# A change to a kernel

A Trainium2 kernel in raw Bass. Each change is traced through the code before it is run; then its result is given, and at the end why.

## The kernel

This version passes the check below. Parts that the changes do not touch are left out, as marked.

~~~python
from contextlib import ExitStack
import numpy as np
import concourse.bass as bass
from concourse import mybir
F32 = mybir.dt.float32
I32 = mybir.dt.int32
U32 = mybir.dt.uint32
BF16 = mybir.dt.bfloat16
F16 = mybir.dt.float16
ALU = mybir.AluOpType
ACT = mybir.ActivationFunctionType
AX_X = mybir.AxisListType.X
P = 128
B, S, D = 4, 256, 256
CTX = 128
T = B * S
TILES = T // P
# ... lines 18 to 22 left out
TWO_PI = 2.0 * np.pi
SIN_SCALE = float(np.float32(TWO_PI * (1 - 2e-7)))
ROUND = 1.5 * 2.0 ** 23
# ... lines 26 to 29 left out
class Order:
    def __init__(self, sem):
        self.sem, self.made, self.turn = sem, 0, None
    def mark(self, ins):
        self.made += 1
        ins.then_inc(self.sem, 1)
    def wait(self, eng):
        eng.wait_ge(self.sem, self.made if self.turn is None else self.turn + self.made)
    def link(self, eng, ins):
        self.mark(ins)
        self.wait(eng)
class Machine:
# ... lines 42 to 51 left out
        self.psum = ctx.enter_context(nc.psum_tensor("psum", [P, 4 * PAIR], F32))
# ... lines 53 to 60 left out
        self.dve_order = Order(self.sem("dve_order"))
# ... lines 62 to 64 left out
    def sb(self, name, shape, dt=F32):
        return self.ctx.enter_context(self.nc.sbuf_tensor(name, shape, dt))
    def sem(self, name):
# ... lines 68 to 70 left out
        assert self.stage_sems <= STAGE_SEMS
# ... lines 72 to 74 left out
    def weight(self, group, name, shape):
# ... lines 76 to 92 left out
def norm_vector(m, dve, n, meanwhile=None):
    nc, o = m.nc, m.dve_order
    for half in range(2):
# ... lines 96 to 98 left out
        for t in tiles:
            dve.wait_ge(o.sem, o.made - len(tiles) + 1 + t - tiles[0])
# ... lines 101 to 104 left out
    for t in range(TILES):
        if t % (TILES // 2) == 0:
            dve.wait_ge(m.rstd_ready, 2 * n + 1 + t // (TILES // 2))
        nc.vector.tensor_scalar(m.h[:, t, :], m.resid[:, t, :], m.moments[:, t, 0:1], m.rstd[:, 1, t:t + 1],
                                ALU.subtract, ALU.mult).then_inc(m.h_ready, 1)
# ... lines 110 to 192 left out
def linear_attention(m, n, j):
# ... lines 194 to 203 left out
    with nc.Block(name="l0_attn") as block:
# ... lines 205 to 223 left out
        def _(act):
            norm_scalar(m, act, j)
            for c in range(KD):
                for i, x in enumerate("qk"):
# ... lines 228 to 231 left out
                    nc.scalar.activation(e[i][:], jobs.pair(name), ACT.Exp).then_inc(phi_in, 1)
                    nc.scalar.activation(r[i][:], jobs.pair(name), ACT.Relu).then_inc(jobs.empty(name), 1)
        @block.vector
        def _(dve):
# ... lines 236 to 238 left out
            for c in range(KD):
# ... lines 240 to 243 left out
                o.wait(dve)
# ... lines 245 to 251 left out
                o.wait(dve)
                for i in range(2):
                    o.mark(nc.vector.tensor_tensor(sums[i][:], e[0][:], sums[i][:], ALU.mult))
                o.wait(dve)
# ... lines 256 to 259 left out
def state_space(m, layer, n):
# ... lines 261 to 278 left out
    SLOTS = 4
    bc = [m.sb(g + f"bc{i}", [P, 2, T]) for i in range(SLOTS)]
    scratch = nc.dram_tensor(g + "scratch", (X_DBL, T), F32).ap()
# ... lines 282 to 290 left out
    with nc.Block(name=g + "block") as block:
        @block.sync
        def _(sp):
# ... lines 294 to 299 left out
            with sp.Fori(1, GROUPS) as i:
                for s in range(SLOTS):
                    sp.wait_ge(read_ready, (i * SLOTS + s - SLOTS + 2) * KD)
                    src = rows[bass.ds(i * SLOTS + s, 1)].rearrange("o a t -> (o a) t")
                    sp.dma_start(bc[s][:], src.partition_broadcast(P)).then_inc(bc_in[s], 16)
        @block.gpsimd
        def _(pool):
# ... lines 307 to 314 left out
            o.wait(pool)
# ... lines 316 to 329 left out
        def _(pe):
# ... lines 331 to 369 left out
            for q in range(2):
                for b in range(2 * q, 2 * q + 2):
                    for lh in range(2):
                        for c in range(KD):
                            at = q * PAIR + (2 * (b % 2) + lh) * D + c * P
                            src = conv[:, c, b * S + lh * P:b * S + (lh + 1) * P]
# ... lines 376 to 378 left out
        def _(act):
# ... lines 380 to 399 left out
            m.act_order.wait(act)
            for c in range(KD):
                nc.scalar.activation(t_sq[:, c, :], t_sq[:, c, :], ACT.Exp, scale=-1.0).then_inc(act_dt, 1)
# ... lines 403 to 415 left out
        def _(dve):
            o = m.dve_order
            dve.sem_inc(scanned, KD)
            dve.sem_inc(read_ready, KD)
# ... lines 420 to 444 left out
            dve.sem_inc(summed, KD)
# ... lines 446 to 472 left out
    times(p, 2.0, relu, ALU.mult, ALU.add, out=delta).then_inc(delta_ready, 1)
ROUTED_BY = 9
GROUP = 4
# ... lines 476 to 484 left out
def experts(m, n, j, tag, routed, top, rows, chunks, ahead, shared=0, normalize=False, floor=None):
    nc = m.nc
    E = routed
    R = routed + (1 if shared else 0)
    K = top
    F = rows * chunks
    PAD = 8 - top
    BLOCKS = -(-((K * T + E * (P - 1)) // P) // GROUP) * GROUP
    GROUPS = BLOCKS // GROUP
# ... lines 494 to 500 stand in the diff
    combine = sb(tag + "combine", [P, TILES, E])
    probs = sb(tag + "probs", [P, TILES, routed + PAD])
# ... lines 503 to 524 stand in the diff
    block16, lane16 = (sb(tag + s, [P, K, TILES], F16) for s in ("block16", "lane16"))
    number16 = sb(tag + "number16", [P, TILES], F16)
    lane_hot = ring("lane_hot", [P, P, TILES], 2, F16)
    block_hot = ring("block_hot", [P, BLOCKS, TILES], 2, F16)
    token_of = sb(tag + "token_of", [P, BLOCKS + 2], U32)
    token_now = ring("token_now", [P, 2], 2, U32)
    open_gate = sb(tag + "open_gate", [P, TILES]) if shared else None
    shared_y = ring("shared_y", [P, D], 2) if shared else None
    up = ring("up", [P, F], 2) if shared else None
# ... lines 534 to 538 left out
    shared_place = lambda e: ahead - shared + e
# ... lines 540 to 546 left out
    y_rows = nc.dram_tensor(tag + "y_rows", (BLOCKS * P, D), F32).ap()
    y_groups = y_rows.rearrange("(g b p) d -> g b p d", b=GROUP, p=P)
    bank = lambda i: m.psum[:, i * 512:(i + 1) * 512]
    logits = bank(4)[:, 0:TILES * R].rearrange("p (t e) -> p t e", e=R)
    rank = bank(5)[:, 0:TILES * E]
    counts = bank(6)[:, 0:E]
    owner_row = bank(6)[:, 0:P]
    table = bank(4)[:, 0:BLOCKS]
    xT_ps = [bank(i)[:, 0:D].rearrange("p (k t) -> p k t", t=P) for i in (0, 1)]
    in_ps = [bank(i)[:, 0:2 * F] for i in (2, 3)]
    gT_ps = [bank(i)[0:rows, 0:chunks * P].rearrange("p (c t) -> p c t", t=P) for i in (4, 5)]
    y_ps = [bank(i)[:, 0:D] for i in (6, 7)]
    (routed_ready, less_max, exps, shared_ready, goes_ready, counted, owner_ready, owners_filled, lists_ready,
     lanes_ready, tokens_ready, tabled, table_ready, h_stored, token_ready, x_turned, xT_ready,
     in_done, silu_done, gate_done, g_turned, gT_ready, down_done, y_ready, filled, may_gather, may_load,
     accumulated) = (
        sem(s) for s in ("logits", "less_max", "exps", "shared", "goes", "counted", "owner", "owners_filled",
                         "lists", "lanes", "tokens", "tabled", "table", "h_stored", "token", "x_turned",
                         "xT", "in_done", "silu", "gate", "g_turned", "gT", "down_done", "y", "filled",
                         "may_gather", "may_load", "accumulated"))
    in_loaded, down_loaded, y_stored = (
        [sem(f"{s}{i}") for i in range(GROUP)] for s in ("in_loaded", "down_loaded", "y_stored"))
    x_loaded, back_loaded = m.gather_sems[tag]
    UNITS = shared * TILES
    if shared:
        assert shared == GROUP
        s_in_ps = [bank(i)[:, 0:2 * F] for i in (0, 1)]
        s_gT_ps = bank(2)[0:rows, 0:chunks * P].rearrange("p (c t) -> p c t", t=P)
        s_y_ps = [bank(i)[:, 0:D] for i in (3, 7)]
        s_in, s_silu, s_gate, s_turned, s_gT, s_down, s_weighed, s_added = (
            sem(s) for s in ("s_in", "s_silu", "s_gate", "s_turned", "s_gT", "s_down", "s_weighed", "s_added"))
    EARLIER = 16 if shared else 0
    def source(name, e):
        return m.dram[tag + name][bass.ds(e, 1)].rearrange("o p x -> (o p) x")
    def shared_tensor(pe, u):
        if u < UNITS:
            t, e = divmod(u, shared)
# ... lines 584 to 591 left out
        if 1 <= u <= UNITS:
# ... lines 593 to 596 left out
            for c in range(chunks):
                ins = nc.tensor.transpose(s_gT_ps[:, c, :], gated[v % 2][:, c * rows:(c + 1) * rows], m.ident[:])
            ins.then_inc(s_turned, 1)
        if u >= 2:
            t, e = divmod(u - 2, shared)
# ... lines 602 to 606 left out
            for c in range(chunks):
                ins = nc.tensor.matmul(s_y_ps[t % 2], lhsT=gatedT[u % 2][:, c, :], rhs=w_down[:, shared_place(e), c, :],
                                       start=(e == 0 and c == 0), stop=(e == shared - 1 and c == chunks - 1))
            ins.then_inc(s_down, 1)
    def shared_scalar(act):
        act.wait_ge(shared_ready, 1)
        for u in range(UNITS + 3):
# ... lines 614 to 624 left out
            if u >= shared and u % shared == 2:
                t = u // shared - 1
                act.wait_ge(s_down, (t + 1) * shared)
# ... lines 628 to 643 left out
    def group_count(eng):
        eng.wait_ge(lists_ready, 2)
        return eng.value_load(more_turns[0:1, 0:1], min_val=0, max_val=GROUPS - FEWEST) + FEWEST
    with nc.Block(name=tag + "block") as block:
        @block.sync
        def _(sp):
            for e in range(shared):
                at = shared_place(e)
                sp.dma_start(w_in[:, at, :, :].rearrange("p c x -> p (c x)"), source("w_in", routed + e)).then_inc(in_loaded[e], 16)
                sp.dma_start(w_down[:, at, :, :].rearrange("p c x -> p (c x)"), source("w_down", routed + e)).then_inc(
                    down_loaded[e], 16)
            def fetch(base, s, first, e):
                for w, name, used, loaded in ((w_in, "w_in", in_done, in_loaded), (w_down, "w_down", down_done, down_loaded)):
                    if first and shared and base + s >= ahead - shared:
                        sp.wait_ge(s_in if w is w_in else s_down, UNITS - shared + s + 1)
                    if not first:
                        sp.wait_ge(used, base + (s - ahead + 1))
                        sp.sem_inc(may_load, 1)
                    if not first or base or shared:
                        sp.wait_ge(loaded[s], base * (16 // GROUP) + (16 if shared else 0))
                    sp.sem_inc(may_load, 1)
# ... lines 665 to 683 left out
        def _(pool):
            norm_gpsimd(m, pool, n)
            m.wait_weights(pool, "routing")
            if shared:
# ... lines 688 to 692 left out
            def next_tokens(i, s, first):
                half = (s + 1) // 2 % 2
                if half == 0 or not first:
                    for k in range(2):
                        pool.wait_ge(x_loaded[2 * half + k], i * 16 + (16 if half == 0 else 0))
                        pool.sem_inc(may_gather, 1)
                nc.gpsimd.tensor_copy(token_now[half][:], token_of[:, bass.ds(i * GROUP + s + 1, 2)]).then_inc(token_ready, 1)
            def gather(i, s, first):
                pool.wait_ge(token_ready, i * 2 + (1 + (s + 1) // 2 if s % 2 == 0 else (s + 1) // 2))
                pool.sem_inc(may_gather, 1)
                if not first:
                    pool.wait_ge(x_turned, i * GROUP + (s - GROUP + 1))
                    pool.sem_inc(may_gather, 1)
# ... lines 706 to 715 left out
            for s in range(GROUP):
                pool.wait_ge(y_stored[s], groups * 16 + 16)
                pool.sem_inc(may_gather, 1)
            for q in range(K * TILES):
                t, c = divmod(q, K)
                if q >= BACKS:
                    pool.wait_ge(accumulated, q - BACKS + 1)
# ... lines 723 to 726 left out
        def _(pe):
            norm_tensor(m, pe, n)
            m.wait_weights(pe, tag)
            for t in range(TILES):
                if t % 4 == 0:
                    wait_hT(m, pe, j, half=t // 4)
                for k in range(KD):
                    ins = nc.tensor.matmul(logits[:, t, :], lhsT=m.hT[:, k, t * P:(t + 1) * P], rhs=router[:, k, :],
                                           start=(k == 0), stop=(k == KD - 1))
            ins.then_inc(routed_ready, 1)
# ... lines 737 to 753 stand in the diff
                    ins = nc.tensor.matmul(table, lhsT=lane_hot[c % 2][:, :, t], rhs=block_hot[c % 2][:, :, t],
                                           start=(c + t == 0), stop=(c == K - 1 and t == TILES - 1))
                ins.then_inc(tabled, 1)
# ... lines 757 to 763 stand in the diff
                    list_tokens(u - ROUTED_BY - 14)
            if shared:
# ... lines 766 to 773 stand in the diff
            def step(base, s, first, last):
                turn = lambda d: base * (16 // GROUP) + ((s - d) // GROUP + 1) * 16 + (EARLIER if d else 0)
                if not last:
                    pe.wait_ge(x_loaded[s % GROUP], turn(0))
                    if not first or s >= 2:
                        pe.wait_ge(xT_ready, base + (s - 1))
                    for k in range(KD):
                        ins = nc.tensor.transpose(xT_ps[s % 2][:, k, :], x[s % GROUP][:, k * P:(k + 1) * P], m.ident[:])
# ... lines 782 to 792 left out
                if (not first or s >= 2) and (not last or s < 2):
# ... lines 794 to 797 left out
                    for c in range(chunks):
                        ins = nc.tensor.transpose(gT_ps[d % 2][:, c, :], gated[d % 2][:, c * rows:(c + 1) * rows],
                                                  m.ident[:])
# ... lines 801 to 808 left out
                        ins = nc.tensor.matmul(y_ps[d % 2], lhsT=gatedT[d % 2][:, c, :], rhs=w_down[:, bass.ds(place(base + d), 1), c, :].rearrange("p o x -> p (o x)"),
                                               start=(c == 0), stop=(c == chunks - 1))
                    ins.then_inc(down_done, 1)
            by_steps(pe, groups, step, 3)
        @block.scalar
        def _(act):
# ... lines 815 to 826 stand in the diff
            act.wait_ge(filled, (GROUPS - FEWEST) * 16)
            def step(base, s, first, last):
                if not last:
                    act.wait_ge(x_turned, base + (s + 1))
                    if not first or s >= 2:
                        act.wait_ge(in_done, base + (s - 1))
# ... lines 833 to 839 left out
                if not first:
                    d = s - 4
                    act.wait_ge(y_ready, base + (d + 2))
                    dst = y_rows.rearrange("(b p) d -> b p d", p=P)[bass.ds(base + d, 1)].rearrange("o p d -> (o p) d")
                    act.dma_start(dst, y[d % GROUP][:]).then_inc(y_stored[d % GROUP], 16)
            by_steps(act, groups, step, 4)
# ... lines 846 to 928 stand in the diff
            o.mark(nc.vector.tensor_copy(block16[:], block_of[:]))
            o.link(dve, nc.vector.scalar_tensor_tensor(out=lane16[:], in0=block_of[:], scalar=-float(P), in1=slot[:],
                                                       op0=ALU.mult, op1=ALU.add))
            for c in range(K):
                if c >= 2:
                    dve.wait_ge(tabled, c - 1)
                o.mark(nc.vector.tensor_tensor(block_hot[c % 2][:], counting[:, 0:BLOCKS, :],
                                               block16[:, c, :].unsqueeze(1).to_broadcast([P, BLOCKS, TILES]), ALU.is_equal))
                nc.vector.tensor_tensor(lane_hot[c % 2][:], counting[:], lane16[:, c, :].unsqueeze(1).to_broadcast([P, P, TILES]),
                                        ALU.is_equal).then_inc(lanes_ready, 1)
                dve.wait_ge(o.sem, o.made)
# ... lines 940 to 948 stand in the diff
                if (not first or s >= 2) and (not last or s < 2):
                    d = s - 2
                    dve.wait_ge(g_turned, base + (d + 1))
                    if not first or d >= 2:
                        dve.wait_ge(down_done, base + (d - 1))
                    nc.vector.tensor_copy(gatedT[d % 2][:], gT_ps[d % 2]).then_inc(gT_ready, 1)
# ... lines 955 to 967 left out
            by_steps(dve, groups, step, 3)
            if normalize:
                o.link(dve, nc.vector.tensor_reduce(row[:], combine[:, :, 0:routed], AX_X, ALU.add))
                if floor is not None:
                    o.link(dve, nc.vector.tensor_scalar(row[:], row[:], floor, None, ALU.max))
# ... lines 973 to 979 stand in the diff
                if c:
                    dve.wait_ge(accumulated, q)
                nc.vector.scalar_tensor_tensor(
                    out=m.resid[:, t, :], in0=back[q % BACKS], scalar=weight[:, c, t:t + 1], in1=m.resid[:, t, :],
                    op0=ALU.mult, op1=ALU.add).then_inc(accumulated, 1)
def rotate(m, dve, jobs, name, swapped, cos, sin, tmp, out, bias=(None, None)):
    nc, o = m.nc, m.dve_order
    for x, table, t, b in ((name, cos, tmp[0], bias[0]), (swapped, sin, tmp[1], bias[1])):
        jobs.wait_filled(dve, x)
        src = jobs.pair(x).rearrange("p (b s) -> p b s", s=S)
        if b is None:
            ins = nc.vector.tensor_tensor(t, src, table, ALU.mult)
        else:
            ins = nc.vector.scalar_tensor_tensor(out=t, in0=src, scalar=b, in1=table, op0=ALU.add, op1=ALU.mult)
# ... lines 994 to 996 left out
class Attention:
    LAG = 16
    BLOCK = 8
# ... lines 1000 to 1003 left out
    ONES = float(np.array([0x3F803F80], np.uint32).view(np.float32)[0])
    def __init__(self, m, tag, heads, causal):
# ... lines 1006 to 1018 left out
        sb, sem = m.sb, lambda s: m.sem(tag + s)
# ... lines 1020 to 1034 left out
        self.ident = sb(tag + "ident", [P, P], BF16)
        if causal:
            self.after = sb(tag + "after", [P, P], BF16)
        (self.rot_ready, self.high, self.residue_ready, self.middle, self.split, self.ones_ready, self.v_ones,
         self.v_ready, self.ident_ready, self.turn_filled, self.turn_emptied, self.neg_ready, self.scored, self.exp_done,
         self.mixed_filled, self.mixed_ready, self.inv_ready,
         self.whole_ready) = (
            sem(s) for s in ("rot_ready", "high", "residue", "middle", "split", "ones", "v_ones", "v_ready", "ident",
# ... lines 1043 to 1048 left out
        self.slots = [x for s in range(self.n + 40) for x in self.slots_of(s)]
    def slots_of(self, s):
        n, blocks = self.n, self.n // self.BLOCK
# ... lines 1052 to 1062 left out
    def slot(self, kind, i):
# ... lines 1064 to 1078 left out
    def rest_vector(self, dve, i, scale):
# ... lines 1080 to 1083 left out
        nc.vector.scalar_tensor_tensor(out=self.residue[i % 2], in0=x, scalar=scale, in1=parts[:, 0, :], op0=ALU.mult,
                                       op1=ALU.subtract).then_inc(self.residue_ready, 1)
    def low(self, eng, ops, i, made):
        parts = self.parts[i]
        eng.wait_ge(self.middle, i + 1)
        ops.tensor_tensor(parts[:, 2, :], self.residue[i % 2], parts[:, 1, :], ALU.subtract).then_inc(made, 1)
# ... lines 1090 to 1099 left out
    def sync(self, sp):
        for span in range(len(self.SPANS)):
            for i, (x, c) in enumerate(self.order):
# ... lines 1103 to 1105 left out
                made = ((self.high, i + 1), (self.middle, i + 1), (self.last_split, 1) if last else (self.split, i + 1))
                for part in range(3):
                    if span == 0:
                        sp.wait_ge(*made[part])
                    self.load(sp, span, i, part)
    def gpsimd(self, pool, n, meanwhile):
# ... lines 1112 to 1117 left out
        for k in range(self.n // self.BLOCK):
# ... lines 1119 to 1123 left out
            else:
                pool.wait_ge(self.turn_emptied, self.slot("max", k * self.BLOCK + self.BLOCK - 1) + 1)
            if k >= 2:
                pool.wait_ge(self.turn_filled, self.slot("neg", k - 2) + 1)
            x = neg[:, 0:2, :].rearrange("p q (h c) -> p q c h", c=self.sides)
            rest = self.neg_rest[:].rearrange("p q (c h) -> p q c h", c=self.sides)
# ... lines 1130 to 1132 left out
            nc.gpsimd.tensor_tensor(parts[:, :, :, 2, :], rest, parts[:, :, :, 1, :], ALU.subtract).then_inc(self.neg_ready, 1)
            pool.wait_ge(self.neg_ready, k + 1)
            b, _, tile, _ = self.head(k * self.BLOCK)
            pool.wait_ge(self.turn_emptied, self.slot("neg", k) + 1)
            for c in range(self.sides):
                rows = self.neg_rows[k % 2][c * 3 * self.per:(c + 1) * 3 * self.per, :]
                dst = self.packed["q"][64 * c + self.rows:64 * c + self.rows + 3, tile:tile + self.per, b * S:(b + 1) * S]
                pool.dma_start(dst, rows).then_inc(self.neg_loaded[k % 2], 16)
    def tensor(self, pe, before_last):
# ... lines 1142 to 1216 left out
        def back(k):
            pe.wait_ge(self.mixed_ready, 2 * k + 2)
            out = room("out", k)
            for qt in range(2):
                for half in range(2):
                    at = qt * S + half * P
                    src = self.mixed[(2 * k + half) % 4][:, qt * P:(qt + 1) * P]
                    ins = nc.tensor.transpose(out[:, at:at + P], src, m.ident[:])
            ins.then_inc(self.turn_filled, 1)
        def features(b):
            pe.wait_ge(self.turn_emptied, self.slot("out", (b + 1) * self.heads // self.BLOCK - 1) + 1)
# ... lines 1228 to 1249 left out
    def scalar(self, act):
        nc, n = self.m.nc, self.n
        for s in range(n + 40):
            i = s - self.LAG
            if 0 <= i < n:
# ... lines 1255 to 1257 left out
                nc.scalar.activation(self.prob[i % 8][:, 0:self.keys], self.bank(3 + i % 3)[:, 0:self.keys],
                                     ACT.Exp).then_inc(self.exp_done, 1)
            quad = (s - 24) // 4
            if s % 4 == 0 and 0 <= quad < n // self.QUAD:
                act.wait_ge(self.mixed_filled, quad + 1)
                if quad >= 4:
                    act.wait_ge(self.turn_filled, self.slot("out", (quad - 4) // 2) + 1)
                nc.scalar.activation(self.mixed[quad % 4], self.bank(6 + quad % 2)[:, 0:S],
                                     ACT.Copy).then_inc(self.mixed_ready, 1)
    def vector(self, dve, before_last):
        nc, n, hd = self.m.nc, self.n, self.hd
        last = ("outT", B - 1)
        for s in range(n + 40):
            for kind, i in self.slots_of(s):
# ... lines 1272 to 1287 left out
                elif kind == "out":
                    src = bank.rearrange("p (q h w) -> p q h w", q=2, w=32)
                    if i:
                        dve.wait_ge(self.turn_emptied, self.slot("out", i - 1) + 1)
                    nc.vector.reciprocal(self.inv[:], src[:, :, :, hd]).then_inc(self.inv_ready, 1)
                    dve.wait_ge(self.inv_ready, i + 1)
                    b, h = divmod(i * self.BLOCK, self.heads)
                    dst = self.out[:, 2 * b:2 * b + 2, h * hd:(h + self.BLOCK) * hd].rearrange("p q (h d) -> p q h d", d=hd)
                    ins = nc.vector.tensor_tensor(dst, src[:, :, :, 0:hd],
                                                  self.inv[:].unsqueeze(3).to_broadcast([P, 2, self.BLOCK, hd]), ALU.mult)
                else:
                    dst = self.m.hT[:, :, i * S:(i + 1) * S]
# ... lines 1300 to 1305 left out
def softmax_attention(m, n, j, tag, heads, causal):
# ... lines 1307 to 1315 left out
    ends = Jobs(m, tag + "end", 2, [("out0", "vector"), ("out1", "vector")])
    own = a.tmp if self_attn else [m.sb(tag + f"tmp{i}", [P, T])[:] for i in range(2)]
# ... lines 1318 to 1320 left out
    else:
        turns = [m.sb(tag + f"turns{i}", [P, T]) for i in range(2)]
# ... lines 1323 to 1325 left out
        angle_filled, turns_ready, table_ready, biased = (m.sem(tag + s) for s in ("angle", "turns", "table", "biased"))
    with nc.Block(name=tag + "block") as block:
# ... lines 1328 to 1341 left out
        def _(pe):
# ... lines 1343 to 1362 left out
            src = m.hT if self_attn else m.ctxT[:].unsqueeze(1)
# ... lines 1364 to 1367 left out
            def out(name, batches):
                pe.wait_ge(a.turn_emptied, a.slot("outT", batches - 1) + 1)
# ... lines 1370 to 1378 left out
        def _(act):
            if not self_attn:
                act.wait_ge(turns_ready, 2)
                for i in range(2):
                    nc.scalar.activation(turns[i][:], turns[i][:], ACT.Sin, scale=SIN_SCALE).then_inc(table_ready, 1)
# ... lines 1384 to 1387 left out
            for q in range(2):
                name = f"v{q}"
                jobs.wait_filled(act, name)
                src = jobs.pair(name).rearrange("p (t h d) -> p t h d", t=4, d=a.hd)
                dst = a.v[:, 4 * q:4 * q + 4, 0:a.width].rearrange("p t (h w) -> p t h w", w=a.stride)[:, :, :, 0:a.hd]
                nc.scalar.activation(dst, src, ACT.Copy).then_inc(jobs.empty(name), 1)
            act.wait_ge(jobs.emptied["scalar"], 2)
            act.sem_inc(a.v_ready, 2)
            a.scalar(act)
        @block.vector
        def _(dve):
            o = m.dve_order
            def angles():
# ... lines 1401 to 1403 left out
                o.wait(dve)
                for i in range(2):
                    o.mark(nc.vector.tensor_scalar(whole[i], turns[i][:], ROUND, -ROUND, ALU.add, ALU.add))
                o.wait(dve)
                for i in range(2):
                    nc.vector.tensor_tensor(turns[i][:], turns[i][:], whole[i], ALU.subtract).then_inc(turns_ready, 1)
# ... lines 1410 to 1413 left out
            nc.vector.tensor_copy(a.ident[:], m.ident[:]).then_inc(a.ident_ready, 1)
            if not self_attn:
                dve.wait_ge(table_ready, 2)
            def turn(i):
# ... lines 1418 to 1421 left out
                dve.sem_inc(a.rot_ready, 1)
# ... lines 1423 to 1430 left out
            def add(name):
                q = ends.at(name)
                ends.wait_filled(dve, name)
                r = m.resid[:, 4 * q:4 * q + 4, :]
                nc.vector.tensor_tensor(r, ends.pair(name).rearrange("p (t d) -> p t d", d=D), r,
                                        ALU.add).then_inc(ends.empty(name), 1)
# ... lines 1437 to 1442 left out
def feature_attention(m, n, j):
# ... lines 1444 to 1446 left out
    HPC, HD = 8, 16
# ... lines 1448 to 1460 left out
    weight = [m.pair(3)[:, 0:HPC * HPC].rearrange("p (k q) -> p k q", q=HPC), m.sb(tag + "weight1", [P, HPC, HPC])[:]]
    att = m.sb(tag + "att", [P, TILES, D])
    (rotated, turns_ready, feats_ready, v_ready, pair_done, weight_done, value_done, att_done) = (
        m.sem(tag + s) for s in ("rotated", "turns", "feats", "v_ready", "pair", "weight", "value", "att"))
    def head_products(eng, ops, c, t, step, done):
        if step == 0:
            q = feats[f"q{c}"][:, t * P:(t + 1) * P].rearrange("p (h f) -> p h f", f=HD)
            k = feats["k0"][:, t * P:(t + 1) * P].rearrange("p (h f) -> p h f", f=HD)
            ops.tensor_tensor(pair_prod[c][:], q.unsqueeze(1).to_broadcast([P, HPC, HPC, HD]),
                              k.unsqueeze(2).to_broadcast([P, HPC, HPC, HD]), ALU.mult).then_inc(done, 1)
# ... lines 1471 to 1477 left out
    scratch = nc.dram_tensor(tag + "scratch", (B, 2 * HPC, S, HD), F32).ap()
    with nc.Block(name=tag + "block") as block:
        @block.sync
        def _(sp):
            for t in range(TILES):
                sp.wait_ge(att_done, 2 * t + 2)
                dst = scratch[t // 2, :, t % 2 * P:(t % 2 + 1) * P, :].rearrange("h s d -> s h d")
                sp.dma_start(dst, att[:, t, :].rearrange("p (h d) -> p h d", d=HD)).then_inc(stored[t // 2], 16)
# ... lines 1486 to 1556 left out
        def _(dve):
# ... lines 1558 to 1569 left out
            nc.vector.tensor_tensor(v[:], jobs.pair("v").rearrange("p (t d) -> p t d", d=P),
                                    w("v_b")[:].unsqueeze(1).to_broadcast([P, TILES, P]), ALU.add).then_inc(jobs.empty("v"), 1)
# ... lines 1572 to 1574 left out
            flat = norm[:].rearrange("p a t h -> p (a t h)")
# ... lines 1576 to 1744 left out
def mx_scale(ops, x, scale):
    n = x.shape[-1] // MX_BLOCK
    blocks = x.rearrange("p (b e) -> p b e", e=MX_BLOCK)
    return ops.tensor_tensor(blocks, blocks, scale.unsqueeze(2).to_broadcast([P, n, MX_BLOCK]), ALU.mult)
def mx_round(m, eng, ops, o, x, work, scale, inv, scaled=True):
    nc = m.nc
    blocks = lambda a: a.rearrange("p (b e) -> p b e", e=MX_BLOCK)
    n = x.shape[-1] // MX_BLOCK
    spread = lambda a: a.unsqueeze(2).to_broadcast([P, n, MX_BLOCK])
    o.link(eng, nc.vector.tensor_reduce(scale, blocks(x), AX_X, ALU.max, apply_absolute_value=True))
# ... lines 1755 to 1760 left out
    ins = ops.tensor_tensor(x, x, work, ALU.subtract)
# ... lines 1762 to 1765 left out
def mx_feed_forward(m, n, j):
# ... lines 1767 to 1769 left out
    INNER = 1024
# ... lines 1771 to 1787 left out
    with nc.Block(name=tag + "block") as block:
# ... lines 1789 to 1799 left out
        def _(pe):
            def turn_weight(i):
# ... lines 1802 to 1805 left out
                for k in range(2):
                    for f in range(KI):
                        if x == "down":
                            chunk, part = 4 * k + f // 2, f % 2
                            src = natural[x][:, part * INNER + chunk * P:part * INNER + (chunk + 1) * P]
                        else:
                            src = natural[x][:, f * D + k * P:f * D + (k + 1) * P]
# ... lines 1813 to 1860 left out
        def _(act):
            def copy_weight(i):
                for k in range(2):
                    act.wait_ge(w_turned, 2 * i + k + 1)
                    dst = (gateT[:, k, :], upT[:, k, :],
# ... lines 1866 to 1926 left out
    m.ident = m.w["ident"]
# ... lines 1928 to 2014 left out
def constants():
# ... lines 2016 to 2040 left out
    turns = freq[which] / TWO_PI * np.where(by_feature % 2, 1, -1)
# ... lines 2042 to 2063 left out
    both = lambda a, order: rows_to_chunks(np.concatenate([a, a[:, order]], axis=1))
# ... lines 2065 to 2130 left out
~~~

## The check

Each version is built for the chip and then run in the instruction-level simulator with its race detector on. The run must end, and the outputs must be finite and agree with the reference within bounds. A version can fail by a data race, a semaphore race, a deadlock, NaN or inf, wrong values, a read of memory that it has not written, or a refusal by the build. The simulator fills memory that was never written with NaN and refuses most reads of bytes that still belong to an earlier tile.

## Change 1, to the kernel above

~~~diff
--- before.py
+++ after.py
@@ -494,7 +494,9 @@
     OWN = E if E <= ahead else E - GROUP
     RUNNING = max(OWN, ahead)
     FEWEST = max(K * T // P, E, RUNNING + GROUP) // GROUP
-    GONE = -2.0
+    GONE, NONE = -3e38, -2e38
+    CHOSEN = float(1 << 14)
+    assert (BLOCKS + TILES) * P < CHOSEN
     sb, sem = m.sb, lambda s: m.sem(tag + s)
     router, iota, token = m.w[tag + "router"], m.w["iota"], m.w["token"]
     ring = lambda name, shape, count, dt=F32: [sb(tag + f"{name}{i}", shape, dt) for i in range(count)]
@@ -503,22 +505,19 @@
     rest = sb(tag + "rest", [P, TILES, routed + PAD])
     best = sb(tag + "best", [P, TILES, 8])
     row = sb(tag + "row", [P, TILES])
-    goes = sb(tag + "goes", [P, TILES, E])
-    before = sb(tag + "before", [P, TILES + 1, E])
-    number = sb(tag + "number", [P, TILES, E])
+    goes = sb(tag + "goes", [P, TILES, E], BF16)
+    tops = sb(tag + "tops", [P, TILES, 8])
+    earlier16, ones16, chosen16, owners_diag = (
+        sb(tag + s, [P, P], BF16) for s in ("earlier16", "ones16", "chosen16", "owners_diag"))
     slots = sb(tag + "slots", [P, TILES, E])
     picked = [sb(tag + f"picked{i}", [P, TILES, E]) for i in range(2)]
-    over = sb(tag + "over", [P, E, TILES])
     blocks, ends, starts = (sb(tag + s, [P, E]) for s in ("blocks", "ends", "starts"))
-    limits = sb(tag + "limits", [P, TILES])
-    earlier = sb(tag + "earlier", [P, TILES])
     turns = sb(tag + "turns", [P, GROUPS])
     slot, weight, block_of = (sb(tag + s, [P, K, TILES]) for s in ("slot", "weight", "block_of"))
     slot_index = sb(tag + "slot_index", [P, K, TILES], U32)
     own = sb(tag + "own", [P, 1])
     first_slots = sb(tag + "first_slots", [P, E])
     owner, groups_f = sb(tag + "owner", [P, 1]), sb(tag + "groups_f", [P, 1])
-    owners_diag = sb(tag + "owners_diag", [P, P])
     owners = sb(tag + "owners", [1, P], I32)
     more_turns = sb(tag + "more_turns", [1, 1], I32)
     counting = sb(tag + "counting", [P, P, TILES], F16)
@@ -737,17 +736,22 @@
             m.wait_weights(pe, "routing")
             def count():
                 pe.wait_ge(goes_ready, 1)
-                nc.tensor.matmul(rank, lhsT=m.w["earlier"][:], rhs=goes[:].rearrange("p t e -> p (t e)"),
-                                 start=True, stop=False)
-                nc.tensor.matmul(rank, lhsT=m.w["ones"][:], rhs=before[:, 0:TILES, :].rearrange("p t e -> p (t e)"),
-                                 start=False, stop=True)
-                nc.tensor.matmul(counts, lhsT=m.w["ones"][:], rhs=before[:, TILES, :], start=True,
-                                 stop=True).then_inc(counted, 1)
+                for t in range(TILES):
+                    ins = nc.tensor.matmul(counts, lhsT=ones16[:], rhs=goes[:, t, :], start=(t == 0), stop=(t == TILES - 1))
+                ins.then_inc(counted, 1)
+                flat = goes[:].rearrange("p t e -> p (t e)")
+                nc.tensor.matmul(rank, lhsT=earlier16[:], rhs=flat, start=True, stop=False)
+                for t in range(TILES - 1):
+                    nc.tensor.matmul(rank[:, (t + 1) * E:].rearrange("p (t e) -> p t e", e=E), lhsT=ones16[:],
+                                     rhs=goes[:, t, :].unsqueeze(1).to_broadcast([P, TILES - 1 - t, E]), start=False, stop=False)
+                nc.tensor.matmul(rank, lhsT=chosen16[:], rhs=flat, start=False, stop=True).then_inc(counted, 1)
             def list_owners():
                 pe.wait_ge(owner_ready, 1)
-                nc.tensor.matmul(owner_row, lhsT=m.w["ones"][:], rhs=owners_diag[:], start=True,
+                nc.tensor.matmul(owner_row, lhsT=ones16[:], rhs=owners_diag[:], start=True,
                                  stop=True).then_inc(owners_filled, 1)
             def list_tokens(c):
+                if shared and c == 0:
+                    pe.wait_ge(shared_ready, 1)
                 pe.wait_ge(lanes_ready, c + 1)
                 pe.wait_ge(tokens_ready, c + 1)
                 for t in range(TILES):
@@ -757,7 +761,7 @@
             for u in range(UNITS + 2 if shared else 0):
                 if u == ROUTED_BY:
                     count()
-                if u == ROUTED_BY + 4:
+                if u == ROUTED_BY + 15:
                     list_owners()
                 shared_tensor(pe, u)
                 if ROUTED_BY + 14 <= u < ROUTED_BY + 14 + K:
@@ -766,8 +770,9 @@
                 pe.wait_ge(s_weighed, TILES)
             else:
                 count()
+                list_tokens(0)
                 list_owners()
-                for c in range(K):
+                for c in range(1, K):
                     list_tokens(c)
             groups = group_count(pe)
             pe.wait_ge(table_ready, 1)
@@ -815,12 +820,13 @@
             norm_scalar(m, act, j)
             act.wait_ge(m.h_ready, TILES * (n + 1))
             act.dma_start(h_rows.rearrange("(t p) d -> p t d", p=P), m.h[:]).then_inc(h_stored, 16)
-            act.wait_ge(less_max, 1)
-            nc.scalar.activation(probs[:, :, 0:routed], probs[:, :, 0:routed], ACT.Exp).then_inc(exps, 1)
             if shared:
+                act.wait_ge(routed_ready, 1)
                 gate = logits[:, :, routed:R].rearrange("p t o -> p (t o)")
                 nc.scalar.activation(open_gate[:], gate, ACT.Sigmoid).then_inc(shared_ready, 1)
                 shared_scalar(act)
+            act.wait_ge(less_max, 1)
+            nc.scalar.activation(probs[:, :, 0:routed], probs[:, :, 0:routed], ACT.Exp).then_inc(exps, 1)
             for s in range(GROUP):
                 act.sem_inc(y_stored[s], 16)
             groups = group_count(act)
@@ -846,83 +852,51 @@
         @block.vector
         def _(dve):
             o = m.dve_order
-            def pick(src, dst):
-                for c in range(K):
-                    o.mark(nc.vector.scalar_tensor_tensor(out=picked[c % 2][:], in0=number[:], scalar=float(c + 1),
-                                                          in1=src[:], op0=ALU.is_equal, op1=ALU.mult))
-                    if c:
-                        dve.wait_ge(o.sem, o.made - 1)
-                        o.mark(nc.vector.tensor_reduce(dst[:, c - 1, :], picked[(c - 1) % 2][:], AX_X, ALU.add))
-                        o.wait(dve)
-                o.wait(dve)
-                o.link(dve, nc.vector.tensor_reduce(dst[:, K - 1, :], picked[(K - 1) % 2][:], AX_X, ALU.add))
             norm_vector(m, dve, n)
             m.wait_weights(dve, "routing")
             m.wait_weights(dve, "consts")
-            o.mark(nc.vector.memset(probs[:, :, routed:], -1.0))
-            o.mark(nc.vector.memset(before[:, 0, :], 0.0))
+            o.mark(nc.vector.memset(probs[:, :, routed:], NONE))
             o.mark(nc.vector.memset(token_of[:, BLOCKS:], 0.0))
             o.mark(nc.vector.tensor_copy(counting[:], iota[:].unsqueeze(2).to_broadcast([P, P, TILES])))
             o.mark(nc.vector.tensor_copy(number16[:], token[:]))
-            o.mark(nc.vector.tensor_scalar(limits[:], iota[:, 0:TILES], 1.0, float(P), ALU.add, ALU.mult))
+            o.mark(nc.vector.tensor_copy(earlier16[:], m.w["earlier"][:]))
+            o.mark(nc.vector.tensor_copy(ones16[:], m.w["ones"][:]))
+            o.mark(nc.vector.tensor_scalar(chosen16[:], m.ident[:], CHOSEN, None, ALU.mult))
             o.mark(nc.vector.tensor_scalar(first_slots[:], iota[:, 0:E], float(P), None, ALU.mult))
             o.mark(nc.vector.scalar_tensor_tensor(out=own[:], in0=token[:, 0:1], scalar=float(E), in1=token[:, 0:1],
                                                   op0=ALU.is_lt, op1=ALU.mult))
-            o.mark(nc.vector.tensor_scalar(earlier[:], iota[:, 0:TILES], float(K), None, ALU.mult))
             o.mark(nc.vector.tensor_scalar(turns[:], iota[:, 0:GROUPS], float(GROUP), None, ALU.mult))
             dve.wait_ge(routed_ready, 1)
-            o.link(dve, nc.vector.tensor_reduce(row[:], logits[:, :, 0:routed], AX_X, ALU.max))
-            nc.vector.tensor_tensor(probs[:, :, 0:routed], logits[:, :, 0:routed],
-                                    row[:].unsqueeze(2).to_broadcast([P, TILES, routed]), ALU.subtract).then_inc(less_max, 1)
-            dve.wait_ge(exps, 1)
-            o.link(dve, nc.vector.tensor_reduce(row[:], probs[:, :, 0:routed], AX_X, ALU.add))
-            o.link(dve, nc.vector.reciprocal(row[:], row[:]))
-            o.link(dve, nc.vector.tensor_tensor(probs[:, :, 0:routed], probs[:, :, 0:routed],
-                                                row[:].unsqueeze(2).to_broadcast([P, TILES, routed]), ALU.mult))
+            o.link(dve, nc.vector.tensor_copy(probs[:, :, 0:routed], logits[:, :, 0:routed]))
             for t in range(TILES):
                 o.mark(nc.vector.max(best[:, t, :], probs[:, t, :]))
             o.wait(dve)
-            o.link(dve, nc.vector.memset(best[:, :, top:], -1.0))
+            o.mark(nc.vector.tensor_copy(row[:], best[:, :, 0]))
+            o.link(dve, nc.vector.memset(best[:, :, top:], NONE))
             for t in range(TILES):
                 o.mark(nc.vector.match_replace(out=rest[:, t, :], in_to_replace=best[:, t, :], in_values=probs[:, t, :],
                                                imm_value=GONE))
             o.wait(dve)
-            o.link(dve, nc.vector.tensor_scalar(goes[:, :, 0:routed], rest[:, :, 0:routed], GONE, None, ALU.is_equal))
-            for t in range(TILES):
-                o.link(dve, nc.vector.tensor_tensor(before[:, t + 1, :], before[:, t, :], goes[:, t, :], ALU.add))
-            dve.sem_inc(goes_ready, 1)
-            o.link(dve, nc.vector.tensor_tensor(combine[:, :, 0:routed], probs[:, :, 0:routed], goes[:, :, 0:routed],
-                                                ALU.mult))
-            flat = lambda a: a[:].rearrange("p t e -> p (t e)")
-            o.link(dve, nc.vector.tensor_tensor_scan(flat(number), flat(goes), flat(goes), 0.0, ALU.add, ALU.max))
-            o.link(dve, nc.vector.tensor_tensor(number[:], number[:], earlier[:].unsqueeze(2).to_broadcast([P, TILES, E]),
-                                                ALU.subtract))
-            o.link(dve, nc.vector.tensor_tensor(number[:], number[:], goes[:], ALU.mult))
+            nc.vector.tensor_scalar(goes[:], rest[:, :, 0:routed], GONE, None, ALU.is_equal).then_inc(goes_ready, 1)
             dve.wait_ge(counted, 1)
-            o.link(dve, nc.vector.tensor_tensor(over[:], counts.unsqueeze(2).to_broadcast([P, E, TILES]),
-                                                limits[:].unsqueeze(1).to_broadcast([P, E, TILES]), ALU.is_gt))
-            o.link(dve, nc.vector.tensor_reduce(blocks[:], over[:], AX_X, ALU.add))
+            o.link(dve, nc.vector.tensor_scalar(blocks[:], counts, 1.0 / P, -(P + 1) / (2.0 * P), ALU.mult, ALU.add))
+            o.link(dve, nc.vector.tensor_scalar(blocks[:], blocks[:], ROUND, None, ALU.add))
+            o.link(dve, nc.vector.tensor_scalar(blocks[:], blocks[:], ROUND, 0.0, ALU.subtract, ALU.max))
             o.link(dve, nc.vector.tensor_tensor_scan(ends[:], blocks[:], blocks[:], float(E), ALU.add, ALU.max))
-            o.link(dve, nc.vector.tensor_scalar(starts[:], ends[:], token[:, 0:1], None, ALU.is_le))
-            o.link(dve, nc.vector.tensor_reduce(owner[:], starts[:], AX_X, ALU.add))
-            o.link(dve, nc.vector.tensor_scalar(owner[:], owner[:], own[:, 0:1], float(E - 1), ALU.add, ALU.min))
-            nc.vector.tensor_scalar(owners_diag[:], m.ident[:], owner[:, 0:1], None, ALU.mult).then_inc(owner_ready, 1)
-            o.link(dve, nc.vector.tensor_scalar(turns[:], turns[:], ends[:, E - 1:E], None, ALU.is_lt))
-            o.link(dve, nc.vector.tensor_reduce(groups_f[:], turns[:], AX_X, ALU.add))
-            o.link(dve, nc.vector.tensor_scalar(more_turns[:, 0:1], groups_f[0:1, :], float(FEWEST), 0.0, ALU.subtract, ALU.max))
-            dve.sem_inc(lists_ready, 1)
-            dve.wait_ge(owners_filled, 1)
-            nc.vector.tensor_copy(owners[:], owner_row[0:1, :]).then_inc(lists_ready, 1)
             o.link(dve, nc.vector.tensor_tensor(starts[:], ends[:], blocks[:], ALU.subtract))
             o.link(dve, nc.vector.tensor_tensor(starts[:], starts[:], iota[:, 0:E], ALU.subtract))
             o.link(dve, nc.vector.tensor_scalar(starts[:], starts[:], 1.0, float(P), ALU.subtract, ALU.mult))
+            dve.wait_ge(counted, 2)
             ranks = rank.rearrange("p (t e) -> p t e", e=E)
             o.mark(nc.vector.tensor_tensor(slots[:], ranks, first_slots[:].unsqueeze(1).to_broadcast([P, TILES, E]), ALU.add))
-            o.link(dve, nc.vector.scalar_tensor_tensor(out=picked[0][:], in0=ranks, scalar=float(P - 1),
+            o.link(dve, nc.vector.scalar_tensor_tensor(out=picked[0][:], in0=ranks, scalar=CHOSEN + P - 1,
                                                        in1=starts[:].unsqueeze(1).to_broadcast([P, TILES, E]),
                                                        op0=ALU.is_gt, op1=ALU.mult))
             o.link(dve, nc.vector.tensor_tensor(slots[:], slots[:], picked[0][:], ALU.add))
-            pick(slots, slot)
+            for t in range(TILES):
+                o.mark(nc.vector.max(tops[:, t, :], slots[:, t, :]))
+            o.wait(dve)
+            o.link(dve, nc.vector.tensor_scalar(slot[:], tops[:, :, 0:K].rearrange("p t k -> p k t"), CHOSEN, None, ALU.subtract))
             o.link(dve, nc.vector.tensor_scalar(block_of[:], slot[:], 1.0 / P, -(P - 1) / (2.0 * P), ALU.mult, ALU.add))
             o.link(dve, nc.vector.tensor_scalar(block_of[:], block_of[:], ROUND, None, ALU.add))
             o.link(dve, nc.vector.tensor_scalar(block_of[:], block_of[:], ROUND, None, ALU.subtract))
@@ -940,9 +914,28 @@
                 nc.vector.tensor_tensor(block_hot[c % 2][:], block_hot[c % 2][:],
                                         number16[:].unsqueeze(1).to_broadcast([P, BLOCKS, TILES]), ALU.mult).then_inc(
                                             tokens_ready, 1)
+                if c == 0:
+                    o.link(dve, nc.vector.tensor_scalar(starts[:], ends[:], token[:, 0:1], None, ALU.is_le))
+                    o.link(dve, nc.vector.tensor_reduce(owner[:], starts[:], AX_X, ALU.add))
+                    o.link(dve, nc.vector.tensor_scalar(owner[:], owner[:], own[:, 0:1], float(E - 1), ALU.add, ALU.min))
+                    nc.vector.tensor_scalar(owners_diag[:], m.ident[:], owner[:, 0:1], None, ALU.mult).then_inc(owner_ready, 1)
+                    o.link(dve, nc.vector.tensor_scalar(turns[:], turns[:], ends[:, E - 1:E], None, ALU.is_lt))
+                    o.link(dve, nc.vector.tensor_reduce(groups_f[:], turns[:], AX_X, ALU.add))
+                    nc.vector.tensor_scalar(more_turns[:, 0:1], groups_f[0:1, :], float(FEWEST), 0.0, ALU.subtract,
+                                            ALU.max).then_inc(lists_ready, 1)
+            dve.wait_ge(owners_filled, 1)
+            nc.vector.tensor_copy(owners[:], owner_row[0:1, :]).then_inc(lists_ready, 1)
             dve.wait_ge(tabled, K)
             nc.vector.tensor_copy(token_of[:, 0:BLOCKS], table).then_inc(table_ready, 1)
             o.link(dve, nc.vector.tensor_copy(slot_index[:], slot[:]))
+            nc.vector.tensor_tensor(probs[:, :, 0:routed], probs[:, :, 0:routed],
+                                    row[:].unsqueeze(2).to_broadcast([P, TILES, routed]), ALU.subtract).then_inc(less_max, 1)
+            dve.wait_ge(exps, 1)
+            o.link(dve, nc.vector.tensor_reduce(row[:], probs[:, :, 0:routed], AX_X, ALU.add))
+            o.link(dve, nc.vector.reciprocal(row[:], row[:]))
+            o.link(dve, nc.vector.tensor_tensor(probs[:, :, 0:routed], probs[:, :, 0:routed],
+                                                row[:].unsqueeze(2).to_broadcast([P, TILES, routed]), ALU.mult))
+            o.link(dve, nc.vector.tensor_tensor(combine[:], probs[:, :, 0:routed], goes[:], ALU.mult))
             groups = group_count(dve)
             dve.sem_inc(y_ready, 1)
             def step(base, s, first, last):
@@ -973,7 +966,12 @@
                 o.link(dve, nc.vector.reciprocal(row[:], row[:]))
                 o.link(dve, nc.vector.tensor_tensor(combine[:, :, 0:routed], combine[:, :, 0:routed],
                                                     row[:].unsqueeze(2).to_broadcast([P, TILES, routed]), ALU.mult))
-            pick(combine, weight)
+            for c in range(K):
+                place_of = tops[:, :, c:c + 1].to_broadcast([P, TILES, E])
+                o.link(dve, nc.vector.tensor_tensor(picked[c % 2][:], slots[:], place_of, ALU.is_equal))
+                o.link(dve, nc.vector.tensor_tensor(picked[c % 2][:], picked[c % 2][:], combine[:], ALU.mult))
+                o.mark(nc.vector.tensor_reduce(weight[:, c, :], picked[c % 2][:], AX_X, ALU.add))
+            o.wait(dve)
             for q in range(K * TILES):
                 t, c = divmod(q, K)
                 dve.wait_ge(back_loaded[q % BACKS], q // BACKS * 16 + 16)
~~~

### Trace

1. The hunks in order.
 - Constants: GONE -3e38, NONE -2e38, CHOSEN 16384, with an assert.
 - Tiles: `goes` becomes BF16; `tops`, `earlier16`, `ones16`, `chosen16` are new; `owners_diag` becomes BF16; `before`, `number`, `over`, `limits`, `earlier` go.
 - PE `count()`: bank 6 first, bank 5 second, `counted` now reaches 2. `list_owners` uses BF16. `list_tokens(0)` waits on `shared_ready`.
 - PE order: `list_owners` moves from u=13 to u=24; without shared experts it follows `list_tokens(0)`.
 - ACT: the gate waits on `routed_ready`; Exp moves behind `shared_scalar`.
 - DVE: selection works on logits, `slots` is sorted with `max`, owner work moves into c==0, softmax comes after the table.
 - DVE tail: `pick` becomes an equality with `tops`.

2. Are the removed names still read? `before`, `number`, `over`, `limits` and the SBUF `earlier` occur only in removed lines; `m.w["earlier"]` is a weight. DVE waits for "routing" and "consts" before copying it. Space: the new rows cost 256 + 768 bytes, and `owners_diag` gives back 256. The removed tiles and narrower `goes` give back 116E + 64. For E of at least 8 this is no growth.

3. Does selection keep K experts? `probs` gets logits in 0:routed and NONE in the 8-K padding columns. `max` yields eight values. The first is copied to `row`, and columns from K up become NONE. `match_replace` turns K real entries and the 8-K pads into GONE. NONE and GONE are distinct finite fp32 values, so `is_equal` gives exact 0 and 1 in `goes`. The row copy reads column 0 while the memset writes from `top`, so they do not overlap. Softmax is monotone, so logits choose the same experts.

4. Are the BF16 matrices ready for PE? The writes of `earlier16`, `ones16` and `chosen16` carry `o.mark`. The later `o.link` on the logits copy waits for every mark before `goes` is issued, and PE waits on `goes_ready`. 16384 is a power of two, exact in BF16; owner values are small integers. Both operands of each new matmul are BF16.

5. PSUM flags in `count()`. Bank 6: t=0 start=True, t=1..6 accumulate, t=7 stop. Bank 5: the `earlier16` matmul covers all TILES*E columns with start=True, setting every bit.
 - t=0 adds tile 0 to columns from E, seven copies.
 - t=3 writes from 4E, four copies.
 - t=6 writes from 7E, one copy.
 - The final `chosen16` matmul covers everything with start=False.
 Each slice has (7-t)*E columns, matching the broadcast `[P, TILES - 1 - t, E]`. All writes are on PE in order, so rank is earlier lanes plus earlier tiles plus 16384 where chosen.

6. Do `blocks` agree with the old threshold count? The value rounded is count/128 - 129/256. Count 0 gives -0.504, rounded to -1, then max 0. Count 128 gives 0.496, so 0. Count 129 gives 0.504, so 1. Count 256 gives 1.496, so 1. These match ceil(count/128)-1 clipped at 0. The ROUND addition is written to fp32 before the subtraction, and each step is linked.

7. Slots. A chosen entry of rank r gives 16384 + r + 128e; overflow applies when r > 127 because the threshold is CHOSEN+127. An unchosen entry is at most 1023 + 128(E-1), below 16384 by the assert, and gets no overflow. So the K largest are exactly the chosen, all distinct. Order by c becomes descending slot, but `slot` and the tail's `weight` both use `tops`, so pairs stay consistent. Sums below 2^24 are exact. `max` needs a row of eight or more; E is not printed, and the Trainium skill gives no minimum length. `tops` has eight columns, all written.

8. Rank and count reads. DVE reads bank 6 after `counted` 1 while PE writes bank 5: separate banks. DVE reads bank 5 only after `counted` 2. `owner_row` overwrites bank 6 after `owner_ready`, behind the linked read of `counts`. Both `counted` increments come from PE in order, so no wait has mixed sources.

9. Does PE deadlock with DVE when shared? UNITS is 32. u=9 runs `count()`. u=23 runs `list_tokens(0)`, needing `lanes_ready` 1 and `tokens_ready` 1. u=24 waits on `owner_ready`, which DVE raises inside c==0 before any wait on `tabled`. DVE at c=2 wants `tabled` 1, already due at u=23. `owners_filled` is waited on only after the loop. The unshared order `list_tokens(0)`, `list_owners`, rest fits the same sequence.

10. Does Exp, now late, close a cycle? ACT finishes `shared_scalar` and then waits on `less_max`. DVE raises that after `tabled` K. The printed DVE list work needs nothing from `exps`, so PE's list work can complete. `shared_scalar` and Pool's shared lines are partly left out; the printed ones wait on `shared_ready` and `s_down`. DVE then waits on `exps`, which follows. No cycle is printed.

11. Bank 4. PE writes `table` after `lanes_ready` 1, which follows the logits copy, and after `shared_ready`, which follows ACT's gate read. Both readers are ordered before the overwrite.

12. Are the two readers ordered with each other? ACT now does `act.wait_ge(routed_ready, 1)` then Sigmoid on `logits[:, :, routed:R]`. DVE does `dve.wait_ge(routed_ready, 1)` then copies `logits[:, :, 0:routed]`. Both touch bank 4 in all quadrants, disjoint columns, with nothing between them. The old gate sat behind `less_max`, after DVE's reads. The Trainium skill's page "PSUM — Partial Sum Buffer" states that ScalarE and VectorE reads of one bank and quadrant at once raise PSUM_COLLISION, reads included. So this is a real chip hazard in the shared variant. As a memory dependency it is read against read on disjoint bytes, with no written value at stake; a failure here requires the detector to count two reads as a bank conflict.

13. Tail and reuse. `picked[0]` at c=2 is rewritten after the link in c=1, which waited for the c=0 reduction. `starts` is overwritten in c==0 after its linked reader. `row` is rewritten after `exps`, which follows `less_max`. `combine` reads `goes`, complete by way of `goes_ready` and `counted`. `more_turns` and `owners` raise `lists_ready` in turn, and `group_count` waits for 2.

14. Weighing. Arithmetic, flags, waits and operand types close. The riskiest new access is ACT's gate read of bank 4: its data is protected by `routed_ready` before and by PE's `shared_ready` wait after, while its overlap with DVE's read stays open as a bank conflict. The second doubt is an E below 8. The forecast is a pass, with a bank conflict the leading alternative.

Verdict before the run: it passes the check (chance of passing: 66 in 100).

### Result

The version failed with a data race.

~~~text
PsumBankConflict: PSUM bank conflict (core 0): Activation READ(psum) and the earlier DVE READ(psum) both use PSUM bank 4, partitions 0-31, and nothing orders them: the earlier instruction is DVE instruction #1084 and engine Activation is only synchronized with DVE instructions through #1073.
Prior Instruction I-8577 : DVE TensorCopy wait:S[l2f_logits]>=1 out=[dt.float32@l2f_probs_set:[[112, 128], [14, 8], [1, 8]]] in=[dt.float32@psum_set+2048:[[4096, 128], [9, 8], [1, 8]]]  update:S[dve_order]++1
Current Instruction I-8134 : ACT Activation wait:S[l2f_logits]>=1 out=[dt.float32@l2f_open_gate_set:[[8, 128], [1, 8]]] in=[dt.float32@psum_set+2056:[[4096, 128], [9, 8]], 0, 1, 0] func=ActivationFunctionType.Sigmoid  update:S[l2f_shared]++1
~~~

## Trying a fix

Step 12 found this. The DVE TensorCopy is the logits copy, offset 2048, and the Activation is the Sigmoid, offset 2056, both in bank 4. ACT is synchronized only through DVE #1073, not #1084. DVE must wait for `shared_ready`, which the Sigmoid already raises.

~~~diff
--- before.py
+++ after.py
@@ -868,4 +868,6 @@
             o.mark(nc.vector.tensor_scalar(turns[:], iota[:, 0:GROUPS], float(GROUP), None, ALU.mult))
             dve.wait_ge(routed_ready, 1)
+            if shared:
+                dve.wait_ge(shared_ready, 1)
             o.link(dve, nc.vector.tensor_copy(probs[:, :, 0:routed], logits[:, :, 0:routed]))
             for t in range(TILES):
~~~

The Sigmoid completes before `shared_ready` reaches 1, so the copy of bank 4 now follows it. No cycle appears: the Sigmoid needs `routed_ready` from PE and `h_ready` from DVE work already issued. No tile or semaphore is added, and the unshared form is untouched. The remaining risk is a second fault behind this one, in the late Exp, the moved owner work or left-out shared lines. The printed orders all close, so a pass is likelier. Chance of passing: 80 in 100.

The patched version passed the check.

The pass confirms that holding the copy behind `shared_ready` removes the conflict; the patched version was not run on a chip. This cures the fault with one needed edge, and all moves of the change remain. Given up is DVE's freedom to begin selection before ACT has finished the Sigmoid, which stands behind `norm_scalar` and the `h_rows` DMA issue. The opposite order, ACT waiting on a semaphore raised by the copy, would also do, so the "must" before the patch is too strong.

## Why change 1 failed

The Trainium skill's page "PSUM — Partial Sum Buffer" forbids two engines to access one bank × quadrant at once, reads against reads included. Before the change, `act.wait_ge(less_max, 1)` stood ahead of the gate, and DVE's last read of `logits` raised `less_max`.

A chip is at risk too: on trn2 the page measured an error status and wrong data for colliding ScalarE and VectorE reads. How often these two short reads overlap there is not run.

The trace in hindsight. Step 12 had the pair and the rule, then treated the case as "read against read on disjoint bytes, with no written value at stake" and made failure depend on how the detector counts reads. The check's list names a data race without mentioning PSUM banks, but the page asks for ordering by bank × quadrant, not by address. That rule was available before the run. Step 14 repeated the error by calling the data of the access protected and leaving the overlap "open" under a forecast of a pass. Its two waits order the gate read against PE, not against DVE, so its sentence that the waits close is false as well.

Smaller points: in the message, `probs` rows are 14 wide with eight routed columns, so `PAD` is 6 and K is 2 for this block. The c=2 trips in steps 9 and 13 therefore do not occur here. The doubt about E below 8 does not apply here either, since E is 8.

To carry over. When a change moves a PSUM access, read or write, on one engine ahead of a wait that ordered it after another engine's access, check the two accesses against each other by bank and quadrant. A common producer semaphore does not order its consumers, and disjoint columns do not help.
